# Conditioned attention block followed by convolution and an int8-quantised matrix product

A Trainium2 kernel in raw Bass, and a series of changes to it. Each change is traced through the code, then its result is given.

The kernel handles 2048 rows in two halves of eight 128-row groups, with five engine programs ordered against each other by named semaphores. In each half the sync engine loads `x` into `xin` and weight pieces into `raw`, gpsimd splits every piece into a high and a low part, and the tensor engine forms projections and 32-by-32 scores per sequence. `run_units` then steps through 128 units per half as a software pipeline: V tiles, PV products `VLEAD` steps behind, output products `YLEAD` steps behind. The scalar engine evacuates V tiles into the eight slots of `vt` and PV products into `oh`; the vector engine makes the softmax and adds into `yacc`. A final loop, `run_groups`, does a convolution, quantises each row and multiplies by `qwb`.

## The inputs

The reference program's inputs, by name, type and shape:

~~~text
x: float32 [64, 32, 512]
cond_128: float32 [64, 128]
fside_S_0: float32 [32]
L0_cond_W0: float32 [128, 128]
L0_cond_b0: float32 [128]
L0_cond_W1: float32 [128, 128]
L0_cond_b1: float32 [128]
L0_cond_W2: float32 [128, 8]
L0_cond_b2: float32 [8]
L0_cond_weight: float32 [8, 32, 32, 1]
L0_cond_bias_k: float32 [8, 32]
L0_attn_Wq: float32 [512, 4096]
L0_attn_bq: float32 [4096]
L0_attn_Wk: float32 [512, 4096]
L0_attn_bk: float32 [4096]
L0_attn_Wv: float32 [512, 4096]
L0_attn_bv: float32 [4096]
L0_attn_Wo: float32 [4096, 512]
L0_attn_bo: float32 [512]
L0_attn_gq: float32 [4096]
L0_attn_gk: float32 [4096]
L0_cond2_weight: float32 [32, 8, 9]
L0_cond2_c_weight: float32 [32, 128]
L0_ffn_qweight_t: int8 [512, 512]
L0_ffn_wscale: float32 [512]
L0_ffn_bias: float32 [512]
~~~

## The kernel

This version passes the check below. Parts that the changes do not touch are left out, as marked.

~~~python
from contextlib import ExitStack
import numpy as np
import concourse.bass as bass
from concourse import mybir
BATCH, SEQ, DM = 64, 32, 512
ROWS = BATCH * SEQ
P = 128
QUADS = P // SEQ
GROUPS = ROWS // P
HALVES = 2
HG = GROUPS // HALVES
HROWS = HG * P
CHUNK = 512
CHUNKS = HROWS // CHUNK
HEADS, HD = 32, 128
INNER = HEADS * HD
KT = DM // P
PAIRS = HEADS // 2
PIECE = 2 * KT * HD
VN = 4 * HD
NEXP = 8
CD = 128
TAPS, TPAR = 9, 4
TSETS = -(-TAPS // TPAR)
PAD = TAPS // 2
XW = DM + 2 * PAD
EPS = 1e-6
SCALE = float(HD) ** -0.5
QMAX = 127.0
ROUND = 1.5 * 2.0 ** 23
PACK = {}
_at = 0
for _name, _n in (("cT", BATCH), ("cTq", BATCH), ("w0", HD), ("w1", HD), ("b0", 1), ("b1", 1), ("w2", NEXP),
                  ("b2", NEXP), ("mix", SEQ * NEXP), ("kb", SEQ), ("kbl", SEQ),
                  ("sign", 1), ("pick", NEXP), ("ccw", SEQ), ("fside", 1), ("convw", TSETS * SEQ),
                  ("bq", HEADS), ("bk", HEADS), ("bv", HEADS), ("gq", HEADS), ("gk", HEADS)):
    PACK[_name] = slice(_at, _at + _n)
    _at += _n
PACK_COLS = _at
UNITS = PAIRS * HG
PROJ = 4 * HEADS
PIECES = HEADS + 2 * PAIRS
VTILES = HEADS // 4 * HG
def program(nc, x, pack, rowc, wqk, wvo, qw, out):
    f32, f32r, bf16 = mybir.dt.float32, mybir.dt.float32r, mybir.dt.bfloat16
    i8, i32 = mybir.dt.int8, mybir.dt.int32
    ACT = mybir.ActivationFunctionType
    ALU = mybir.AluOpType
    AX = mybir.AxisListType.X
    x1d = nc.dram_tensor("x1_scratch", (ROWS, DM), f32).ap()
    ctx = ExitStack()
    with ctx:
        def sb(name, shape, dt, stack=ctx):
            return stack.enter_context(nc.sbuf_tensor(name, shape, dt))
        def sem(name):
            return ctx.enter_context(nc.semaphore(name))
# ... lines 57 to 69 left out
        def c_(name):
            return cst[:, PACK[name]]
# ... lines 72 to 111 left out
        SL = 4
        xim = [sb(f"xim{i}", [P, QUADS, XW], f32, ffn) for i in range(SL)]
        xg = [sb(f"xg{i}", [P, DM], f32, ffn) for i in range(SL)]
        qwi = sb("qwi", [P, KT, DM], i8, ffn)
        qwb = sb("qwb", [P, KT, DM], bf16, ffn)
        ident = sb("ident", [P, P], bf16, ffn)
        yc = [sb(f"yc{i}", [P, DM], f32, ffn) for i in range(2)]
        qf = [sb(f"qf{i}", [P, DM], f32, ffn) for i in range(2)]
        qr = [sb(f"qr{i}", [P, DM], f32, ffn) for i in range(2)]
        qb = [sb(f"qb{i}", [P, DM], bf16, ffn) for i in range(2)]
        qT = [sb(f"qTr{i}", [P, KT, P], bf16, ffn) for i in range(2)]
        st = [sb(f"st{i}", [P, 4], f32, ffn) for i in range(SL)]
        zz = [sb(f"zz{i}", [P, DM], f32, ffn) for i in range(2)]
        zo = [sb(f"zo{i}", [P, DM], f32, ffn) for i in range(SL)]
        ffn.close()
        ps = ctx.enter_context(nc.psum_tensor("ps", [P, 8, 512], f32))
        s_cst = sem("s_cst")
        s_rows = sem("s_rows")
        s_x = sem("s_x")
        s_raw = [sem("s_raw0"), sem("s_raw1")]
        s_cut = sem("s_cut")
        s_split = sem("s_split")
        s_init = sem("s_init")
        s_gs = sem("s_gs")
        s_hc = sem("s_hc")
        s_bv = sem("s_bv")
        s_mlp = sem("s_mlp")
        s_gel = sem("s_gel")
# ... lines 140 to 142 left out
        s_mp = sem("s_mp")
        s_mp1 = sem("s_mp1")
        s_mix = sem("s_mix")
        s_bd = sem("s_bd")
        s_bsh = sem("s_bsh")
        s_bdb = sem("s_bdb")
        s_ht = sem("s_ht")
        s_hth = sem("s_hth")
        s_htl = sem("s_htl")
        s_yi = sem("s_yi")
        s_proj = sem("s_proj")
        s_pev = sem("s_pev")
        s_acc = sem("s_acc")
        s_sc = sem("s_sc")
        s_sev = sem("s_sev")
        s_tot = sem("s_tot")
        s_mean = sem("s_mean")
        s_sqrt = sem("s_sqrt")
        s_sm = sem("s_sm")
# ... lines 162 to 181 left out
        s_qT = sem("s_qT")
        s_d = sem("s_d")
        s_xb = sem("s_xb")
        s_z = sem("s_z")
        s_zo = sem("s_zo")
        s_out = [sem(f"s_out{i}") for i in range(SL)]
        VB, Y0, S0, O0 = (0, 1, 6, 7), 2, 4, 4
        def rnd(t):
            return t.bitcast(f32)
        VLEAD = 9
        YLEAD = VLEAD + 1
        FILL, TURN = YLEAD + 2, 4 * HG
        PT = TURN // HG
        TURNS = UNITS // TURN - 1
        def run_units(eng, step):
            for k in range(FILL):
                step(0, k)
            with eng.Fori(0, TURNS) as i:
                for k in range(FILL, FILL + TURN):
                    step(i, k)
            for k in range(FILL, TURN + YLEAD):
                step(TURNS, k)
        def live(i, k):
            return k >= 0 and not (isinstance(i, int) and TURN * i + k >= UNITS)
        def run_groups(eng, step):
            for k in range(2 * SL - 1):
                step(0, k)
            with eng.Fori(0, GROUPS // SL - 2) as i:
                for k in range(2 * SL - 1, 3 * SL - 1):
                    step(i, k)
            for k in range(2 * SL - 1, 3 * SL - 1):
                step(GROUPS // SL - 2, k)
        def there(i, k):
            return k >= 0 and not (isinstance(i, int) and SL * i + k >= GROUPS)
        def products(c):
            n = 4 * SEQ * NEXP
            return prod[:, (c % 2) * n:(c % 2 + 1) * n].rearrange("p (g m e) -> p g m e", g=4, e=NEXP)
        def mix_products(eng, c):
            wide = [P, 4, SEQ, NEXP]
            return eng.tensor_tensor(
                products(c), c_("mix").rearrange("p (o m e) -> p o m e", o=1, e=NEXP).to_broadcast(wide),
                att[:, 4 * c:4 * c + 4, :].rearrange("p g (o e) -> p g o e", o=1).to_broadcast(wide), ALU.mult)
        block = ctx.enter_context(nc.Block())
        @block.sync
        def _(sp):
            sp.dma_start(cst[:], pack).then_inc(s_cst, 16)
            xr = x.rearrange("(h g p) n -> h p g n", h=HALVES, p=P)
            x1r = x1d.rearrange("(h g p) n -> h p g n", h=HALVES, p=P)
            xo = xin.rearrange("p (g n) -> p g n", g=HG)
            for h in range(HALVES):
                if h:
                    sp.wait_ge(s_pt, h * PAIRS)
                sp.dma_start(xo, xr[h]).then_inc(s_x, 16)
                for s in range(2):
                    if h:
                        sp.wait_ge(s_split, h * PIECES + s - 1)
                    sp.dma_start(raw[s][:], wqk[s]).then_inc(s_raw[s], 16)
                if h:
                    sp.wait_ge(s_ya, h * UNITS)
                    sp.dma_start(x1r[h - 1], yacc[:]).then_inc(s_x1, 16)
                with sp.Fori(1, HEADS // 2) as i:
                    for s in range(2):
                        sp.wait_ge(s_split, 2 * i + (h * PIECES + s - 1))
                        sp.dma_start(raw[s][:], wqk[bass.ds(2 * i + s, 1)].rearrange("a p n -> p (a n)")
                                     ).then_inc(s_raw[s], 16)
                with sp.Fori(0, PAIRS) as i:
                    for s in range(2):
                        sp.wait_ge(s_split, 2 * i + (h * PIECES + HEADS + s - 1))
                        sp.dma_start(raw[s][:], wvo[bass.ds(2 * i + s, 1)].rearrange("a p n -> p (a n)")
                                     ).then_inc(s_raw[s], 16)
# ... lines 252 to 254 left out
            def load(g, s):
                for t in range(TPAR):
                    sp.dma_start(xim[s][32 * t:32 * t + 32, :, PAD - t:PAD - t + DM],
                                 chan[bass.ds(g, 1)].rearrange("a i q n -> i (a q) n")).then_inc(s_xim[s], 16)
            def rows_in(g, s):
                sp.dma_start(xg[s][:], rowg[bass.ds(g, 1)].rearrange("a p n -> p (a n)")).then_inc(s_xg[s], 16)
            def result(g, s):
                sp.wait_ge(s_zo, g + 1)
                sp.dma_start(outg[bass.ds(g, 1)].rearrange("a p n -> p (a n)"), zo[s][:]).then_inc(s_out[s], 16)
            sp.wait_ge(s_fin, 1)
            sp.wait_ge(s_x1, 16)
            for c in range(CHUNKS):
                for s in range(c * SL // CHUNKS, (c + 1) * SL // CHUNKS):
                    load(s, s)
                sp.wait_ge(s_ya, HALVES * UNITS - HG + (c + 1) * HG // CHUNKS)
                g = slice(c * HG // CHUNKS, (c + 1) * HG // CHUNKS)
                sp.dma_start(x1r[HALVES - 1][:, g], yacc[:, g]).then_inc(s_x1, 16)
            for s in range(SL):
                rows_in(s, s)
            for s in range(SL):
                sp.wait_ge(s_cv, s + 1)
                load(s + SL, s)
            sp.wait_ge(s_x1, 16 * (HALVES - 1 + CHUNKS))
            with sp.Fori(1, GROUPS // SL - 1) as i:
                for s in range(SL):
                    sp.wait_ge(s_cv, SL * i + s + 1)
                    load(SL * i + s + SL, s)
                    result(SL * i + s - SL, s)
# ... lines 283 to 288 left out
            for s in range(SL):
                sp.wait_ge(s_out[s], 16 * (GROUPS // SL))
        @block.gpsimd
        def _(pool):
            pool.dma_start(rows[:], rowc).then_inc(s_rows, 16)
            nc.gpsimd.memset(ones[:], 1.0).then_inc(s_init, 1)
            nc.gpsimd.memset(bd[:], 0.0).then_inc(s_init, 1)
            nc.gpsimd.memset(rnd(bdb[:]), 0.0).then_inc(s_init, 1)
            nc.gpsimd.memset(rnd(onesr[:]), 1.0).then_inc(s_init, 1)
            def split(h, k, s, n, used, hi, lo):
                if used:
                    pool.wait_ge(*used)
                pool.wait_ge(s_raw[s], 16 * n)
                nc.gpsimd.tensor_tensor(hi, raw[s][:], ones[:, 0:1].to_broadcast([P, PIECE]), ALU.mult
                                        ).then_inc(s_cut, 1)
                pool.wait_ge(s_cut, h * PIECES + k + 1)
                nc.gpsimd.tensor_tensor(lo, raw[s][:], rnd(hi), ALU.subtract).then_inc(s_split, 1)
            pool.wait_ge(s_cst, 16)
            pool.wait_ge(s_att, 6)
            mix_products(nc.gpsimd, 1).then_inc(s_mp1, 1)
            pool.wait_ge(s_init, 4)
            for h in range(HALVES):
                for s in range(2):
                    split(h, s, s, h * (PIECES // 2) + 1, h and (s_v, h * VTILES), w1h[s], w1l[s])
                with pool.Fori(1, HEADS // 2) as i:
                    for s in range(2):
                        split(h, 2 * i + s, s, h * (PIECES // 2) + i + 1, (s_proj, h * PROJ + 8 * i + 4 * (s - 1)),
                              w1h[s], w1l[s])
                def v_weights(n, slot, m, used):
                    c = slice(m * PIECE, (m + 1) * PIECE)
                    split(h, HEADS + 4 * n + 3 + m, 1 - m, h * (PIECES // 2) + HEADS // 2 + 2 * n + 2 + m, used,
                          wv[slot][:, 0, c], wv[slot][:, 1, c])
                def o_weights(i, s, used):
                    piece = 4 * i + 2 + 3 * s
                    split(h, HEADS + piece, s, h * (PIECES // 2) + HEADS // 2 + 2 * i + 2 + s, used,
                          woh[s][:], wol[s][:])
# ... lines 325 to 328 left out
                o_weights(0, 0, h and (s_y, h * UNITS))
                pool.wait_ge(s_sc, h * HEADS + HEADS)
                pool.wait_ge(s_acc, h * PROJ + PROJ)
                for s in range(2):
                    nc.gpsimd.memset(pt[s][:], 0.0).then_inc(s_ptz, 1)
                for m in range(2):
                    v_weights(0, 1, m, (s_proj, (h + 1) * PROJ))
# ... lines 336 to 343 left out
                for s in range(2):
                    split(h, PIECES - 2 + s, s, (h + 1) * (PIECES // 2),
                          (s_y, h * UNITS + HG * (PAIRS - 3 + s)), woh[s][:], wol[s][:])
            pool.wait_ge(s_v, HALVES * VTILES)
            pool.wait_ge(s_pt, HALVES * PAIRS)
            nc.gpsimd.memset(ident[:], 0.0).then_inc(s_init, 1)
            for s in range(SL):
                nc.gpsimd.memset(xim[s][:, :, 0:PAD], 0.0)
                last = nc.gpsimd.memset(xim[s][:, :, DM:XW], 0.0)
            last.then_inc(s_fin, 1)
            pool.wait_ge(s_init, 5)
            nc.gpsimd.affine_select(out=ident[:], in_=ident[:], compare_op=ALU.not_equal, fill=1.0, base=0,
                                    pattern=[[-1, P]], channel_multiplier=1).then_inc(s_fin, 1)
            with pool.Fori(0, GROUPS // SL) as i:
                for s in range(SL):
                    pool.wait_ge(s_xg[s], 16 * i + 16)
                    nc.gpsimd.tensor_tensor(xg[s][:], xg[s][:], rows[:, 2, :], ALU.add).then_inc(s_xb, 1)
        @block.tensor
        def _(pe):
            mm = nc.tensor.matmul
            pe.wait_ge(s_cst, 16)
            mm(ps[:, 4, 0:BATCH], c_("w0"), c_("cT"), start=True, stop=True).then_inc(s_mlp, 1)
            for q in range(QUADS):
                last = mm(ps[32 * q:32 * q + 32, 7, 0:GROUPS], c_("ccw"),
                          c_("cTq")[:, q * GROUPS:(q + 1) * GROUPS], start=True, stop=True,
                          tile_position=(0, 32 * q))
            last.then_inc(s_mlp, 1)
            pe.wait_ge(s_gel, 1)
            mm(ps[:, 5, 0:BATCH], c_("w1"), gel1[:], start=True, stop=True).then_inc(s_mlp, 1)
            pe.wait_ge(s_rep, 1)
            pe.wait_ge(s_init, 4)
            for q in range(QUADS):
                last = mm(ps[32 * q:32 * q + 32, 6, 0:GROUPS * NEXP], ones[:, 0:32],
                          gw[:].rearrange("p (g q) e -> p q g e", q=QUADS)[:, q], start=True, stop=True,
                          tile_position=(0, 32 * q))
            last.then_inc(s_mlp, 1)
            def proj(h, i, s, first):
                pe.wait_ge(s_split, h * PIECES + i + 1)
                for m in range(4):
# ... lines 383 to 387 left out
                    for kt in range(KT):
                        w = slice((m // 2) * KT * HD + kt * HD, (m // 2) * KT * HD + (kt + 1) * HD)
                        for j, (a, b) in enumerate(((w1h, hTh), (w1l, hTh), (w1h, hTl))):
                            last = mm(ps[:, m, :], a[s][:, w], b[:, kt, c * CHUNK:(c + 1) * CHUNK],
                                      start=kt == 0 and j == 0, stop=kt == KT - 1 and j == 2)
                    last.then_inc(s_proj, 1)
            def scores(h, i, s, first):
                pe.wait_ge(s_pev, h * PROJ + 4 * i + 4)
                if not first:
                    pe.wait_ge(s_sev, h * HEADS + i - 1)
                for g in range(HG):
                    for q in range(QUADS):
                        r = slice(g * P + 32 * q, g * P + 32 * q + 32)
                        last = mm(ps[32 * q:32 * q + 32, S0 + s, g * SEQ:(g + 1) * SEQ], qk[0][s][:, r],
                                  qk[1][s][:, r], start=True, stop=True, tile_position=(0, 32 * q))
                last.then_inc(s_sc, 1)
            for h in range(HALVES):
                pe.wait_ge(s_x, 16 * h + 16)
                if h:
                    pe.wait_ge(s_vev, h * VTILES)
                def biased(t):
                    if t == 0:
                        pe.wait_ge(s_bdb, h + 1)
                    c = t // KT
                    mm(ps[:, VB[t % 4], :], onesr[:], bdb[:, 4 * c:4 * c + 4, :].rearrange("p g r -> p (g r)"),
                       start=False, stop=True).then_inc(s_ht, 1)
                for t in range(2 * KT):
                    c, kt = t // KT, t % KT
# ... lines 416 to 443 left out
                for c in range(CHUNKS):
                    pe.wait_ge(s_sev, h * HEADS + HEADS - 1 + c)
                    mm(ps[:, S0 + c, :], ones[:], acc[:, 1, c * CHUNK:(c + 1) * CHUNK], start=True, stop=True)
                for g in range(HG):
                    last = mm(ps[:, 3, g:g + 1], acc[:, 0, g * P:(g + 1) * P], ones[:, 0:1], start=True, stop=True)
                last.then_inc(s_tot, 1)
                def step(i, k):
                    if live(i, k):
                        n, g, four = k // 2, k // 2 % HG, k // (2 * HG)
                        if k == 0:
                            pe.wait_ge(s_split, h * PIECES + HEADS + 2)
                        elif k % (2 * HG) == 0:
                            pe.wait_ge(s_split, h * PIECES + HEADS + 8 * i + 4 * four + 1)
                        if k >= 8 and k % 2 == 0:
                            pe.wait_ge(s_vev, h * VTILES + TURN // 2 * i + n - 3)
                        for kt in (0, 1) if k % 2 == 0 else (2, 3):
                            c = slice(kt * VN, (kt + 1) * VN)
                            for j, (a, b) in enumerate(((hTh, 0), (hTl, 0), (hTh, 1))):
                                last = mm(ps[:, VB[n % 4], :], a[:, kt, g * P:(g + 1) * P], wv[four % 2][:, b, c],
                                          start=kt == 0 and j == 0, stop=kt == KT - 1 and j == 2)
                        if k % 2:
                            last.then_inc(s_v, 1)
                    u = k - VLEAD
                    if live(i, u):
                        s, g = (u // HG) % 2, u % HG
                        pe.wait_ge(s_vev, h * VTILES + TURN // 2 * i + HG * (u // (2 * HG)) + g + 1)
                        if u >= 2:
                            pe.wait_ge(s_ol, h * UNITS + TURN * i + u - 1)
                        if g == 0:
                            pe.wait_ge(s_pt, h * PAIRS + PT * i + u // HG + 1)
                        for hh in range(2):
                            last = mm(ps[:, O0 + u % 2, hh * P:(hh + 1) * P], vt[:, g, (2 * s + hh) * HD:(2 * s + hh + 1) * HD],
                                      pt[s][:, hh, g, :], start=True, stop=True)
                        last.then_inc(s_pv, 1)
                    u = k - YLEAD
                    if live(i, u):
                        s, g = (u // HG) % 2, u % HG
                        if g == 0:
                            n = u // HG
                            last = isinstance(i, int) and PT * i + n == PAIRS - 1
                            pe.wait_ge(s_split, (h + 1) * PIECES if last else
                                       h * PIECES + HEADS + 8 * i + 2 * n + 3 + n % 2)
                        pe.wait_ge(s_ol, h * UNITS + TURN * i + u + 1)
                        if u >= 2:
                            pe.wait_ge(s_ya, h * UNITS + TURN * i + u - 1)
                        for hh in range(2):
                            for j, (a, b) in enumerate(((oh, woh), (ol, woh), (oh, wol))):
                                last = mm(ps[:, Y0 + u % 2, :], a[u % 2][:, hh, :],
                                          b[s][:, hh * DM:(hh + 1) * DM], start=hh == 0 and j == 0,
                                          stop=hh == 1 and j == 2)
                        last.then_inc(s_y, 1)
                run_units(pe, step)
            def group(i, k):
# ... lines 497 to 520 left out
                if there(i, w):
                    pe.wait_ge(s_qT, SL * i + w + 1)
                    if w >= 2:
                        pe.wait_ge(s_z, SL * i + w - 1)
                    elif w == 0:
                        pe.wait_ge(s_qwb, 1)
                    for kt in range(KT):
                        last = mm(ps[:, 6 + w % 2, :], qT[w % 2][:, kt, :], qwb[:, kt, :], start=kt == 0,
                                  stop=kt == KT - 1)
                    last.then_inc(s_d, 1)
            pe.wait_ge(s_ya, HALVES * UNITS)
            pe.wait_ge(s_vev, HALVES * VTILES)
            run_groups(pe, group)
        @block.scalar
        def _(act):
            fn = nc.scalar.activation
            act.wait_ge(s_mlp, 1)
            fn(gel1[:], ps[:, 4, 0:BATCH], ACT.Gelu, bias=c_("b0")).then_inc(s_gel, 1)
            act.wait_ge(s_mlp, 3)
            fn(gel2[:], ps[:, 5, 0:BATCH], ACT.Gelu, bias=c_("b1")).then_inc(s_gel, 1)
            act.wait_ge(s_att, 3)
            fn(att[:], att[:], ACT.Exp).then_inc(s_atx, 1)
            def blocks(h):
                act.wait_ge(s_init, 4)
                if h:
                    act.wait_ge(s_ht, h * 2 * KT)
                for c in range(CHUNKS):
                    act.wait_ge(s_mix, CHUNKS * h + c + 1)
                    for q in range(QUADS):
                        r = slice(32 * q, 32 * q + 32)
                        last = fn(bd[r, 4 * c:4 * c + 4, r], mixT[r, h * HG + 4 * c:h * HG + 4 * c + 4, :], ACT.Copy)
                    last.then_inc(s_bd, 1)
            blocks(0)
            for h in range(HALVES):
# ... lines 555 to 558 left out
                def evac(i, s, j, first):
                    n = 2 * i + s
                    fn(hcur[s][:], hc[:, :, bass.ds(n, 1)].rearrange("p a o -> p (a o)"), ACT.Copy).then_inc(s_hc, 1)
                    act.wait_ge(s_hc, h * HEADS + n + 1)
                    bq, bk, _, g, gb = (hcur[s][:, j:j + 1] for j in range(5))
                    for m in range(4):
# ... lines 565 to 571 left out
                        if m < 2:
                            fn(qk[0][s][:, c], ps[:, m, :], ACT.Identity, bias=gb, scale=g).then_inc(s_pev, 1)
                        else:
                            fn(qk[1][s][:, c], ps[:, m, :], ACT.Identity, bias=bk).then_inc(s_pev, 1)
                act.wait_ge(s_gs, 2)
                evac(0, 0, 0, True)
# ... lines 578 to 581 left out
                act.wait_ge(s_mean, 3 * h + 2)
                fn(mean[:], mean[:], ACT.Sqrt).then_inc(s_sqrt, 1)
                def exps(i, n):
                    act.wait_ge(s_sm, h * 6 * PAIRS + 6 * PT * i + 6 * n + 3)
                    fn(smb[:], sma[:], ACT.Exp).then_inc(s_exp, 1)
                exps(0, 0)
                if h + 1 < HALVES:
                    blocks(h + 1)
                def step(i, k):
                    if k % 2 == 0 and live(i, k - 2):
                        n = (k - 2) // 2
                        act.wait_ge(s_v, h * VTILES + TURN // 2 * i + n + 1)
                        if n >= HG:
                            act.wait_ge(s_pv, h * UNITS + TURN * i + 2 * HG * (n // HG - 1) + HG + n % HG + 1)
                        fn(vt[:, n % HG, :], ps[:, VB[n % 4], :], ACT.Copy).then_inc(s_vev, 1)
                    if live(i, k) and k % HG == 7 and live(i, k + HG):
                        exps(i, k // HG + 1)
                    u = k - VLEAD
                    if live(i, u):
                        s = (u // HG) % 2
                        if u % HG == 0:
                            fn(bvp[s][:], hc[:, 2, bass.ds(2 * PT * i + 2 * (u // HG), 2)], ACT.Copy).then_inc(s_bv, 1)
                            act.wait_ge(s_bv, h * PAIRS + PT * i + u // HG + 1)
                        act.wait_ge(s_pv, h * UNITS + TURN * i + u + 1)
                        if u >= 2:
                            act.wait_ge(s_y, h * UNITS + TURN * i + u - 1)
                        for hh in range(2):
                            last = fn(oh[u % 2][:, hh, :], ps[:, O0 + u % 2, hh * P:(hh + 1) * P], ACT.Identity,
                                      bias=bvp[s][:, hh:hh + 1])
                        last.then_inc(s_oh, 1)
                run_units(act, step)
            act.wait_ge(s_ya, HALVES * UNITS)
            act.dma_start(qwi[:].rearrange("p k n -> p (k n)").bitcast(i32), qw).then_inc(s_qw, 16)
            def group(i, k):
                if k == 2:
                    act.wait_ge(s_qw, 16)
                    fn(qwb[:], qwi[:], ACT.Copy).then_inc(s_qwb, 1)
                if there(i, k):
                    n = SL * i + k
                    act.wait_ge(s_cst, 16)
                    act.wait_ge(s_cv, n + 1)
                    if k >= 2:
                        act.wait_ge(s_q, 6 * n - 6)
                    fn(yc[k % 2][:], ps[:, k % SL, :], ACT.Identity, bias=convb[:, bass.ds(n, 1)]
                       ).then_inc(s_yc, 1)
                v = k - 2
                if there(i, v):
                    act.wait_ge(s_tr, SL * i + v + 1)
                    if v >= 2:
                        act.wait_ge(s_d, SL * i + v - 1)
                    fn(qT[v % 2][:].rearrange("p k r -> p (k r)"), ps[:, 4 + v % 2, 0:256].bitcast(bf16),
                       ACT.Copy).then_inc(s_qT, 1)
            run_groups(act, group)
        @block.vector
        def _(dve):
            tt, ts, stt = nc.vector.tensor_tensor, nc.vector.tensor_scalar, nc.vector.scalar_tensor_tensor
            red = nc.vector.tensor_reduce
            dve.wait_ge(s_cst, 16)
            nc.vector.tensor_copy(hc[:, 0:3, :].rearrange("p a n -> p (a n)"),
                                  cst[:, PACK["bq"].start:PACK["bv"].stop])
            tt(hc[:, 3, :], c_("gq"), c_("gk"), ALU.mult).then_inc(s_gs, 1)
            dve.wait_ge(s_gs, 1)
            tt(hc[:, 4, :], hc[:, 3, :], c_("bq"), ALU.mult).then_inc(s_gs, 1)
            dve.wait_ge(s_mlp, 2)
            ts(convb[:], ps[:, 7, 0:GROUPS], c_("fside"), None, ALU.add)
            dve.wait_ge(s_gel, 2)
            tt(gw[:], gel2[:].rearrange("p (b o) -> p b o", o=1).to_broadcast([P, BATCH, NEXP]),
               c_("w2").rearrange("p (o e) -> p o e", o=1).to_broadcast([P, BATCH, NEXP]), ALU.mult
               ).then_inc(s_rep, 1)
            a3 = amt[:, 0:GROUPS].rearrange("p (g o) -> p g o", o=1).to_broadcast([P, GROUPS, NEXP])
# ... lines 652 to 660 left out
            dve.wait_ge(s_atx, 1)
            red(amt[:, GROUPS:], att[:], AX, ALU.add).then_inc(s_att, 1)
            dve.wait_ge(s_att, 4)
            nc.vector.reciprocal(amt[:, GROUPS:], amt[:, GROUPS:]).then_inc(s_att, 1)
            dve.wait_ge(s_att, 5)
            tt(att[:], att[:], r3, ALU.mult).then_inc(s_att, 1)
            dve.wait_ge(s_att, 6)
            def mixing(c):
                if c == 1:
                    dve.wait_ge(s_mp1, 1)
                else:
                    if c:
                        dve.wait_ge(s_mix, c)
                    mix_products(nc.vector, c).then_inc(s_mp, 1)
                    dve.wait_ge(s_mp, max(1, c))
                red(mixT[:, 4 * c:4 * c + 4, :], products(c), AX, ALU.add).then_inc(s_mix, 1)
            def biases(h):
                if h:
                    dve.wait_ge(s_ht, h * 2 * KT)
                    dve.wait_ge(s_bdb, h)
                share = atts[:, h * HG:(h + 1) * HG].rearrange("p (g o) -> p g o", o=1).to_broadcast([P, HG, SEQ])
                for n, w in enumerate(("kb", "kbl")):
                    last = tt(bsh[:, n], share,
                              c_(w).rearrange("p (o i) -> p o i", o=1).to_broadcast([P, HG, SEQ]), ALU.mult)
                last.then_inc(s_bsh, 1)
                dve.wait_ge(s_bsh, 2 * h + 1)
                for q in range(QUADS):
                    r = slice(32 * q, 32 * q + 32)
                    last = ts(bdb[r, :, r], bsh[r, 0], 1.0, None, ALU.mult)
                last.then_inc(s_bsh, 1)
                dve.wait_ge(s_bsh, 2 * h + 2)
                for q in range(QUADS):
                    r = slice(32 * q, 32 * q + 32)
                    last = stt(bdb[r, :, r], rnd(bdb[r, :, r]), c_("sign")[r], bsh[r, 1], ALU.mult, ALU.add)
                last.then_inc(s_bdb, 1)
            mixing(0)
            tt(attd[:], att[:], c_("pick").rearrange("p (o e) -> p o e", o=1).to_broadcast([P, GROUPS, NEXP]),
               ALU.mult).then_inc(s_att, 1)
            dve.wait_ge(s_att, 7)
            red(atts[:], attd[:], AX, ALU.add).then_inc(s_att, 1)
            dve.wait_ge(s_att, 8)
            dve.wait_ge(s_init, 4)
# ... lines 703 to 705 left out
            for h in range(HALVES):
                for t in range(2 * KT):
                    dve.wait_ge(s_hth, h * 2 * KT + t + 1)
                    d = (slice(None), t % KT, slice((t // KT) * CHUNK, (t // KT + 1) * CHUNK))
                    tt(hTl[d], ps[:, VB[t % 4], :], rnd(hTh[d]), ALU.subtract).then_inc(s_htl, 1)
                if h:
                    dve.wait_ge(s_x1, 16 * h)
                dve.wait_ge(s_x, 16 * h + 16)
                tt(yacc[:], xin.rearrange("p (g n) -> p g n", g=HG),
                   rows[:, 0:1, :].to_broadcast([P, HG, DM]), ALU.add).then_inc(s_yi, 1)
                if h == 0:
                    biases(1)
                    for c in range(CHUNKS, HALVES * CHUNKS):
                        mixing(c)
                def squares(n, first):
                    for m in range(4):
                        a = acc[:, m // 2, (m % 2) * CHUNK:(m % 2 + 1) * CHUNK]
                        dve.wait_ge(s_pev, h * PROJ + 4 * n + m + 1)
                        if first:
                            nc.vector.tensor_copy(a, sq[m][:]).then_inc(s_acc, 1)
                        else:
                            dve.wait_ge(s_acc, h * PROJ + 4 * n + m - 3)
                            tt(a, a, sq[m][:], ALU.add).then_inc(s_acc, 1)
                def score_out(n, s):
                    dve.wait_ge(s_sc, h * HEADS + n + 1)
                    ts(sc[:, bass.ds(n * HG * SEQ, HG * SEQ)], ps[:, S0 + s, 0:HG * SEQ], 1.0, None, ALU.mult
                       ).then_inc(s_sev, 1)
                squares(0, True)
                with dve.Fori(0, HEADS // 2 - 1) as i:
                    squares(2 * i + 1, False)
                    score_out(2 * i, 0)
                    squares(2 * i + 2, False)
                    score_out(2 * i + 1, 1)
                squares(HEADS - 1, False)
                score_out(HEADS - 2, 0)
                score_out(HEADS - 1, 1)
                dve.wait_ge(s_tot, h + 1)
                mk = mean[:, 0:HG * SEQ].rearrange("p (g j) -> p g j", j=SEQ)
                for c in range(CHUNKS):
                    for q in range(QUADS):
                        r = slice(32 * q, 32 * q + 32)
                        ts(mk[r, 4 * c:4 * c + 4, :],
                           ps[r, S0 + c, :].rearrange("p (g r) -> p g r", g=4)[:, :, r],
                           1.0 / INNER, EPS, ALU.mult, ALU.add)
                ts(mean[:, HG * SEQ:], ps[:, 3, 0:HG], 1.0 / INNER, EPS, ALU.mult, ALU.add).then_inc(s_mean, 1)
                dve.wait_ge(s_mean, 3 * h + 1)
                nc.vector.reciprocal(mean[:], mean[:]).then_inc(s_mean, 1)
                dve.wait_ge(s_sqrt, h + 1)
                stt(rr[:], mk, SCALE,
                    mean[:, HG * SEQ:].rearrange("p (g o) -> p g o", o=1).to_broadcast([P, HG, SEQ]),
                    ALU.mult, ALU.mult).then_inc(s_mean, 1)
                dve.wait_ge(s_mean, 3 * h + 3)
                def softmax(i, n, part):
                    b = h * 6 * PAIRS + 6 * PT * i + 6 * n
                    wide = [P, 2 * HG, SEQ]
                    if part == 0:
                        if h or n:
                            dve.wait_ge(s_pt, h * PAIRS + PT * i + n)
                        tt(sma[:].rearrange("p (a g) j -> p a (g j)", a=2),
                           sc[:, bass.ds((PT * i + n) * 2 * HG * SEQ, 2 * HG * SEQ)
# ... lines 766 to 775 left out
                    elif part == 4:
                        dve.wait_ge(s_exp, h * PAIRS + PT * i + n + 1)
                        red(smr[:], smb[:], AX, ALU.add).then_inc(s_sm, 1)
                    elif part == 5:
                        dve.wait_ge(s_sm, b + 4)
                        nc.vector.reciprocal(smr[:], smr[:]).then_inc(s_sm, 1)
                        dve.wait_ge(s_sm, b + 5)
                        tt(sma[:], smb[:], smr[:].rearrange("p (g o) -> p g o", o=1).to_broadcast(wide),
                           ALU.mult).then_inc(s_sm, 1)
                    elif part == 6:
                        dve.wait_ge(s_sm, b + 6)
# ... lines 787 to 795 left out
                def step(i, k):
                    u = k - VLEAD
                    if live(i, u):
                        dve.wait_ge(s_oh, h * UNITS + TURN * i + u + 1)
                        for hh in range(2):
                            last = stt(ol[u % 2][:, hh, :], ps[:, O0 + u % 2, hh * P:(hh + 1) * P],
                                       c_("bv")[:, bass.ds(2 * PT * i + 2 * (u // HG) + hh, 1)],
                                       rnd(oh[u % 2][:, hh, :]), ALU.add, ALU.subtract)
                        last.then_inc(s_ol, 1)
                    u = k - YLEAD
                    if live(i, u):
                        dve.wait_ge(s_y, h * UNITS + TURN * i + u + 1)
                        tt(yacc[:, u % HG, :], yacc[:, u % HG, :], ps[:, Y0 + u % 2, :], ALU.add
                           ).then_inc(s_ya, 1)
                    u = k - 4
                    if live(i, u) and live(i, u + HG - u % HG):
                        softmax(i, u // HG + 1, u % HG)
                run_units(dve, step)
            def group(i, k):
                if there(i, k):
# ... lines 816 to 818 left out
                    dve.wait_ge(s_yc, n + 1)
                    red(am, a[:], AX, ALU.max, apply_absolute_value=True).then_inc(s_q, 1)
                    dve.wait_ge(s_q, 6 * n + 1)
                    ts(guarded, am, 1.0 / QMAX, 1e-12, ALU.mult, ALU.max).then_inc(s_q, 1)
                    ts(isc, am, 1.0 / QMAX, None, ALU.mult)
                    dve.wait_ge(s_q, 6 * n + 2)
                    nc.vector.reciprocal(inv, guarded).then_inc(s_q, 1)
                    dve.wait_ge(s_q, 6 * n + 3)
                    ts(b[:], a[:], inv, QMAX, ALU.mult, ALU.min).then_inc(s_q, 1)
                    dve.wait_ge(s_q, 6 * n + 4)
                    ts(qr[k % 2][:], b[:], -QMAX, ROUND, ALU.max, ALU.add).then_inc(s_q, 1)
                    dve.wait_ge(s_q, 6 * n + 5)
                    if k >= 2:
                        dve.wait_ge(s_tr, n - 1)
                    ts(qb[k % 2][:], qr[k % 2][:], -ROUND, None, ALU.add).then_inc(s_q, 1)
                w = k - 3
                if there(i, w):
# ... lines 836 to 841 left out
                    if w >= SL:
                        dve.wait_ge(s_out[w % SL], 16 * i + 16 * (w // SL))
                    tt(zo[w % SL][:], zz[w % 2][:], xg[w % SL][:], ALU.add).then_inc(s_zo, 1)
            run_groups(dve, group)
def kernel(x, cond_128, fside_S_0, L0_cond_W0, L0_cond_b0, L0_cond_W1, L0_cond_b1, L0_cond_W2, L0_cond_b2,
# ... lines 847 to 863 left out
    a[:, PACK["mix"]] = np.tile(mix.reshape(SEQ, -1), (QUADS, 1))
# ... lines 865 to 868 left out
    a[:, PACK["kb"]] = np.tile(kb, (QUADS, 1))
    a[:, PACK["kbl"]] = np.tile(kbl, (QUADS, 1))
# ... lines 871 to 873 left out
    a[:, PACK["pick"]] = np.tile(pick, (QUADS, 1))
    sign = np.zeros((SEQ, 1), f)
    sign[0:NEXP], sign[NEXP:2 * NEXP] = 1.0, -1.0
    a[:, PACK["sign"]] = np.tile(sign, (QUADS, 1))
    a[:, PACK["ccw"]] = np.asarray(L0_cond2_c_weight).T
    a[:, PACK["fside"]] = np.tile(np.asarray(fside_S_0), QUADS)[:, None]
# ... lines 880 to 905 left out
    aps = [nc.dram_tensor(k, v.shape, mybir.dt.from_np(v.dtype), kind="ExternalInput").ap()
           for k, v in arrays.items()]
    out = nc.dram_tensor("out", (ROWS, DM), mybir.dt.float32, kind="ExternalOutput").ap()
# ... lines 909 to 912 left out
~~~

## The check

Each version is built for the chip and then run in the instruction-level simulator with its race detector on. The run must end, and the outputs must be finite and agree with the reference within bounds. A version can fail by a data race (a PSUM bank conflict among them), a semaphore race, a deadlock, NaN or inf, wrong values, a read of memory that it has not written, or a refusal by the build. The simulator fills memory that was never written with NaN and refuses most reads of bytes that still belong to an earlier tile.

## Change 1, to the kernel above

This one passes the check and is taken as given; a later change starts from it.

~~~diff
--- before.py
+++ after.py
@@ -472,8 +472,9 @@
                         if g == 0:
                             pe.wait_ge(s_pt, h * PAIRS + PT * i + u // HG + 1)
                         for hh in range(2):
-                            last = mm(ps[:, O0 + u % 2, hh * P:(hh + 1) * P], vt[:, g, (2 * s + hh) * HD:(2 * s + hh + 1) * HD],
-                                      pt[s][:, hh, g, :], start=True, stop=True)
+                            d = slice((2 * s + hh) * HD, (2 * s + hh + 1) * HD)
+                            last = mm(ps[:, O0 + u % 2, hh * P:(hh + 1) * P], vt[:, g, d], pt[s][:, hh, g, :],
+                                      start=True, stop=True)
                         last.then_inc(s_pv, 1)
                     u = k - YLEAD
                     if live(i, u):
~~~

## Change 2, on top of change 1

This one passes the check and is taken as given; some later changes start from it.

~~~diff
--- before.py
+++ after.py
@@ -125,6 +125,7 @@
         zo = [sb(f"zo{i}", [P, DM], f32, ffn) for i in range(SL)]
         ffn.close()
         ps = ctx.enter_context(nc.psum_tensor("ps", [P, 8, 512], f32))
+        s_net = sem("s_net")
         s_cst = sem("s_cst")
         s_rows = sem("s_rows")
         s_x = sem("s_x")
@@ -529,6 +530,7 @@
                         last = mm(ps[:, 6 + w % 2, :], qT[w % 2][:, kt, :], qwb[:, kt, :], start=kt == 0,
                                   stop=kt == KT - 1)
                     last.then_inc(s_d, 1)
+            pe.wait_ge(s_cst, 16)
             pe.wait_ge(s_ya, HALVES * UNITS)
             pe.wait_ge(s_vev, HALVES * VTILES)
             run_groups(pe, group)
@@ -601,7 +603,8 @@
                     if live(i, u):
                         s = (u // HG) % 2
                         if u % HG == 0:
-                            fn(bvp[s][:], hc[:, 2, bass.ds(2 * PT * i + 2 * (u // HG), 2)], ACT.Copy).then_inc(s_bv, 1)
+                            fn(bvp[s][:], hc[:, 2, bass.ds(2 * PT * i + 2 * (u // HG), 2)], ACT.Copy
+                               ).then_inc(s_bv, 1)
                             act.wait_ge(s_bv, h * PAIRS + PT * i + u // HG + 1)
                         act.wait_ge(s_pv, h * UNITS + TURN * i + u + 1)
                         if u >= 2:
~~~

## Change 3, to the kernel above

~~~diff
--- before.py
+++ after.py
@@ -188,7 +188,7 @@
         VB, Y0, S0, O0 = (0, 1, 6, 7), 2, 4, 4
         def rnd(t):
             return t.bitcast(f32)
-        VLEAD = 9
+        VLEAD = 11
         YLEAD = VLEAD + 1
         FILL, TURN = YLEAD + 2, 4 * HG
         PT = TURN // HG
@@ -588,8 +588,8 @@
                 if h + 1 < HALVES:
                     blocks(h + 1)
                 def step(i, k):
-                    if k % 2 == 0 and live(i, k - 2):
-                        n = (k - 2) // 2
+                    if k % 2 == 0 and live(i, k - 4):
+                        n = (k - 4) // 2
                         act.wait_ge(s_v, h * VTILES + TURN // 2 * i + n + 1)
                         if n >= HG:
                             act.wait_ge(s_pv, h * UNITS + TURN * i + 2 * HG * (n // HG - 1) + HG + n % HG + 1)
@@ -728,8 +728,12 @@
                             tt(a, a, sq[m][:], ALU.add).then_inc(s_acc, 1)
                 def score_out(n, s):
                     dve.wait_ge(s_sc, h * HEADS + n + 1)
-                    ts(sc[:, bass.ds(n * HG * SEQ, HG * SEQ)], ps[:, S0 + s, 0:HG * SEQ], 1.0, None, ALU.mult
-                       ).then_inc(s_sev, 1)
+                    for q in range(QUADS):
+                        r = slice(32 * q, 32 * q + 32)
+                        last = ts(sc[r, bass.ds(n * HG * SEQ, HG * SEQ)].rearrange("p (g j) -> p g j", g=HG),
+                                  ps[r, S0 + s, :].rearrange("p (g a j) -> p g a j", g=HG, a=2)[:, :, q % 2, :],
+                                  1.0, None, ALU.mult)
+                    last.then_inc(s_sev, 1)
                 squares(0, True)
                 with dve.Fori(0, HEADS // 2 - 1) as i:
                     squares(2 * i + 1, False)
~~~

The change raises `VLEAD` to 11, evacuates V tiles two steps later, and makes `score_out` copy each quadrant from alternating 32-column blocks of the score bank. Two things are to be checked: whether each `vt` tile is evacuated before the scalar engine waits on a `s_pv` count that needs it, and whether the columns `score_out` reads are those where `scores` writes each quadrant's products.

In step k the tensor engine computes PV unit u = k - 11. Unit u = 16f + g is the first to need V tile 8f + g, and it comes in step 16f + g + 11. The scalar engine evacuates that tile in step 16f + 2g + 4. For g = 7 both are step 16f + 18, and inside a scalar step the evacuation stands before the `s_pv` wait; smaller g leaves 7 - g steps of slack. The first place holds.

`scores` writes `g * SEQ:(g + 1) * SEQ` for g = 0 to 7, so each head fills columns 0 to 255 of bank `S0 + s`. The new `score_out` views all 512 columns as eight blocks of 64 and takes columns 64g + 32(q % 2) onward. For quadrant 0 and g = 4 that is 256 to 287.

Before the first `score_out(2 * i, 0)`, the printed writers of bank 4 are that head's scores and the `w0` matmul into `0:BATCH`. The full-bank matmul of `acc` waits for `s_sev` at 31 or more. So the first copy reads PSUM that nothing has written. Blocks 1 to 3 are wrong besides, holding other groups' products, but the unwritten columns belong to the same first instruction.

Verdict: it reads memory that it has not written, or goes out of bounds.

Result: the version read memory that it had not written, or went out of bounds.

~~~text
RuntimeError: Attempt to read data for psum tensor ps (id: 1) accessed memory that's partially uninitialized
~~~

## Change 4, on top of change 2

~~~diff
--- before.py
+++ after.py
@@ -31,8 +31,8 @@
 PACK = {}
 _at = 0
 for _name, _n in (("cT", BATCH), ("cTq", BATCH), ("w0", HD), ("w1", HD), ("b0", 1), ("b1", 1), ("w2", NEXP),
-                  ("b2", NEXP), ("mix", SEQ * NEXP), ("kb", SEQ), ("kbl", SEQ),
-                  ("sign", 1), ("pick", NEXP), ("ccw", SEQ), ("fside", 1), ("convw", TSETS * SEQ),
+                  ("b2", NEXP), ("ccw", SEQ), ("mix", SEQ * NEXP), ("kb", SEQ), ("kbl", SEQ),
+                  ("sign", 1), ("pick", NEXP), ("fside", 1), ("convw", TSETS * SEQ),
                   ("bq", HEADS), ("bk", HEADS), ("bv", HEADS), ("gq", HEADS), ("gk", HEADS)):
     PACK[_name] = slice(_at, _at + _n)
     _at += _n
@@ -150,7 +150,6 @@
         s_ht = sem("s_ht")
         s_hth = sem("s_hth")
         s_htl = sem("s_htl")
-        s_yi = sem("s_yi")
         s_proj = sem("s_proj")
         s_pev = sem("s_pev")
         s_acc = sem("s_acc")
@@ -225,7 +224,9 @@
         block = ctx.enter_context(nc.Block())
         @block.sync
         def _(sp):
-            sp.dma_start(cst[:], pack).then_inc(s_cst, 16)
+            early = PACK["mix"].start
+            sp.dma_start(cst[:, 0:early], pack[:, 0:early]).then_inc(s_net, 16)
+            sp.dma_start(cst[:, early:], pack[:, early:]).then_inc(s_cst, 16)
             xr = x.rearrange("(h g p) n -> h p g n", h=HALVES, p=P)
             x1r = x1d.rearrange("(h g p) n -> h p g n", h=HALVES, p=P)
             xo = xin.rearrange("p (g n) -> p g n", g=HG)
@@ -362,7 +363,7 @@
         @block.tensor
         def _(pe):
             mm = nc.tensor.matmul
-            pe.wait_ge(s_cst, 16)
+            pe.wait_ge(s_net, 16)
             mm(ps[:, 4, 0:BATCH], c_("w0"), c_("cT"), start=True, stop=True).then_inc(s_mlp, 1)
             for q in range(QUADS):
                 last = mm(ps[32 * q:32 * q + 32, 7, 0:GROUPS], c_("ccw"),
@@ -716,7 +717,7 @@
                     dve.wait_ge(s_x1, 16 * h)
                 dve.wait_ge(s_x, 16 * h + 16)
                 tt(yacc[:], xin.rearrange("p (g n) -> p g n", g=HG),
-                   rows[:, 0:1, :].to_broadcast([P, HG, DM]), ALU.add).then_inc(s_yi, 1)
+                   rows[:, 0:1, :].to_broadcast([P, HG, DM]), ALU.add)
                 if h == 0:
                     biases(1)
                     for c in range(CHUNKS, HALVES * CHUNKS):
~~~

The change moves `ccw` earlier in `PACK`, loads `cst` by two DMAs signalling `s_net` and `s_cst`, starts the tensor engine on `s_net`, and removes `s_yi`. Two things are to be checked: whether every reader of `cst` is ordered after the DMA that fills its columns, and whether the writes of `yacc` stay ordered before its later accesses without `s_yi`.

`PACK` now runs `cT` 0–63, `cTq` 64–127, `w0` 128–255, `w1` 256–383, `b0`, `b1`, `w2`, `b2`, then `ccw` 402–433, and `mix` starts at 434. The tensor engine waits `s_net` at 16 and reads `w0`, `cT`, `ccw`, `cTq` and `w1`, all below 434. The scalar engine reads `b0` after `s_mlp` 1 and `b1` after `s_mlp` 3; the vector engine reads `w2` after `s_mlp` 2. Matmuls behind the `s_net` wait raise those counts, so these early columns have landed. `mix`, `bq` to `gk`, `fside`, `kb` and `pick` are read behind `s_cst` at 16, which the second DMA supplies. Every printed reader is ordered.

No printed line waits on `s_yi`. The vector queue is strict FIFO (the Trainium skill, "PSUM — Partial Sum Buffer"), so the starting write of `yacc` precedes the `ol` instructions that raise `s_ol`. The tensor engine waits `s_ol` before raising `s_y`, and the vector engine waits `s_y` before each addition to `yacc`. The stores wait on `s_ya`, and half 1's starting write waits `s_x1` at 16. The order of `yacc` stands without `s_yi`.

Verdict: it passes the check.

Result: the version passed the check.

## Change 5, to the kernel above

~~~diff
--- before.py
+++ after.py
@@ -396,10 +396,10 @@
                 if not first:
                     pe.wait_ge(s_sev, h * HEADS + i - 1)
                 for g in range(HG):
-                    for q in range(QUADS):
-                        r = slice(g * P + 32 * q, g * P + 32 * q + 32)
-                        last = mm(ps[32 * q:32 * q + 32, S0 + s, g * SEQ:(g + 1) * SEQ], qk[0][s][:, r],
-                                  qk[1][s][:, r], start=True, stop=True, tile_position=(0, 32 * q))
+                    for q in range(QUADS // 2):
+                        r = slice(g * P + 64 * q, g * P + 64 * q + 64)
+                        last = mm(ps[64 * q:64 * q + 64, S0 + s, 64 * g:64 * g + 64], qk[0][s][:, r],
+                                  qk[1][s][:, r], start=True, stop=True, tile_position=(0, 64 * q))
                 last.then_inc(s_sc, 1)
             for h in range(HALVES):
                 pe.wait_ge(s_x, 16 * h + 16)
@@ -728,8 +728,12 @@
                             tt(a, a, sq[m][:], ALU.add).then_inc(s_acc, 1)
                 def score_out(n, s):
                     dve.wait_ge(s_sc, h * HEADS + n + 1)
-                    ts(sc[:, bass.ds(n * HG * SEQ, HG * SEQ)], ps[:, S0 + s, 0:HG * SEQ], 1.0, None, ALU.mult
-                       ).then_inc(s_sev, 1)
+                    for q in range(QUADS):
+                        r = slice(32 * q, 32 * q + 32)
+                        last = ts(sc[r, bass.ds(n * HG * SEQ, HG * SEQ)].rearrange("p (g j) -> p g j", g=HG),
+                                  ps[r, S0 + s, :].rearrange("p (g a j) -> p g a j", g=HG, a=2)[:, :, q % 2, :],
+                                  1.0, None, ALU.mult)
+                    last.then_inc(s_sev, 1)
                 squares(0, True)
                 with dve.Fori(0, HEADS // 2 - 1) as i:
                     squares(2 * i + 1, False)
~~~

The change computes scores in 64-by-64 blocks, two per group, and has `score_out` copy one 32-column half of each block per quadrant. Two things are to be checked: whether the half chosen by `q % 2` holds each quadrant's products within its own sequence, and whether the one `s_sev` increment after four copies covers all reads of the bank before it is rewritten.

A matmul's output partitions follow the columns of its stationary operand, here `qk[0][s][:, r]`, and its output columns follow `qk[1][s][:, r]`. With 64 rows in `r`, block q of group g puts two sequences on partitions 64q to 64q + 63, and the keys of the same two in columns 64g to 64g + 63. Eight groups fill 512 columns, exactly one 2 KiB bank. Quadrant 2q + b holds sequence 2q + b, whose own keys are columns 64g + 32b onward. `score_out` picks half `q % 2` of its quadrant index, which is b. It stores them at g * 32 + j of the head's slice of `sc`, so each quadrant receives its own sequence's products.

The four copies stand on the vector queue, and `last` is the fourth. Vector instructions run in strict FIFO (the Trainium skill, "PSUM — Partial Sum Buffer"), so its completion follows the three earlier reads. Before head i rewrites bank `S0 + s`, the tensor engine waits `s_sev` at `h * HEADS + i - 1`. The bank's previous head is i - 2, whose copies give increment i - 1. One increment per head covers all four reads.

Verdict: it passes the check.

Result: the version passed the check.

## Change 6, on top of change 2

~~~diff
--- before.py
+++ after.py
@@ -31,8 +31,8 @@
 PACK = {}
 _at = 0
 for _name, _n in (("cT", BATCH), ("cTq", BATCH), ("w0", HD), ("w1", HD), ("b0", 1), ("b1", 1), ("w2", NEXP),
-                  ("b2", NEXP), ("mix", SEQ * NEXP), ("kb", SEQ), ("kbl", SEQ),
-                  ("sign", 1), ("pick", NEXP), ("ccw", SEQ), ("fside", 1), ("convw", TSETS * SEQ),
+                  ("b2", NEXP), ("ccw", SEQ), ("mix", SEQ * NEXP), ("kb", SEQ), ("kbl", SEQ),
+                  ("sign", 1), ("pick", NEXP), ("fside", 1), ("convw", TSETS * SEQ),
                   ("bq", HEADS), ("bk", HEADS), ("bv", HEADS), ("gq", HEADS), ("gk", HEADS)):
     PACK[_name] = slice(_at, _at + _n)
     _at += _n
@@ -150,7 +150,6 @@
         s_ht = sem("s_ht")
         s_hth = sem("s_hth")
         s_htl = sem("s_htl")
-        s_yi = sem("s_yi")
         s_proj = sem("s_proj")
         s_pev = sem("s_pev")
         s_acc = sem("s_acc")
@@ -225,7 +224,9 @@
         block = ctx.enter_context(nc.Block())
         @block.sync
         def _(sp):
-            sp.dma_start(cst[:], pack).then_inc(s_cst, 16)
+            early = PACK["mix"].start
+            sp.dma_start(cst[:, 0:early], pack[:, 0:early]).then_inc(s_net, 16)
+            sp.dma_start(cst[:, early:], pack[:, early:]).then_inc(s_cst, 16)
             xr = x.rearrange("(h g p) n -> h p g n", h=HALVES, p=P)
             x1r = x1d.rearrange("(h g p) n -> h p g n", h=HALVES, p=P)
             xo = xin.rearrange("p (g n) -> p g n", g=HG)
@@ -362,7 +363,7 @@
         @block.tensor
         def _(pe):
             mm = nc.tensor.matmul
-            pe.wait_ge(s_cst, 16)
+            pe.wait_ge(s_net, 16)
             mm(ps[:, 4, 0:BATCH], c_("w0"), c_("cT"), start=True, stop=True).then_inc(s_mlp, 1)
             for q in range(QUADS):
                 last = mm(ps[32 * q:32 * q + 32, 7, 0:GROUPS], c_("ccw"),
@@ -530,7 +531,6 @@
                         last = mm(ps[:, 6 + w % 2, :], qT[w % 2][:, kt, :], qwb[:, kt, :], start=kt == 0,
                                   stop=kt == KT - 1)
                     last.then_inc(s_d, 1)
-            pe.wait_ge(s_cst, 16)
             pe.wait_ge(s_ya, HALVES * UNITS)
             pe.wait_ge(s_vev, HALVES * VTILES)
             run_groups(pe, group)
@@ -716,7 +716,7 @@
                     dve.wait_ge(s_x1, 16 * h)
                 dve.wait_ge(s_x, 16 * h + 16)
                 tt(yacc[:], xin.rearrange("p (g n) -> p g n", g=HG),
-                   rows[:, 0:1, :].to_broadcast([P, HG, DM]), ALU.add).then_inc(s_yi, 1)
+                   rows[:, 0:1, :].to_broadcast([P, HG, DM]), ALU.add)
                 if h == 0:
                     biases(1)
                     for c in range(CHUNKS, HALVES * CHUNKS):
~~~

The change splits the `cst` load over `s_net` and `s_cst`, reorders `PACK`, removes `s_yi`, and leaves the tensor engine without a wait on `s_cst`. Two things are to be checked: whether tensor-engine reads of columns from `mix` onward are ordered after the second DMA through other semaphores, and whether the columns before `mix` hold every operand the first matmuls read.

With the late wait gone, the tensor engine has no `s_cst` wait of its own. It does pass `pe.wait_ge(s_rep, 1)` early on. `s_rep` is raised by the vector instruction that writes `gw`, and the vector program begins with `dve.wait_ge(s_cst, 16)`. The DMA of `cst[:, early:]` supplies exactly 16, so `s_rep` at 1 implies that the columns from `mix` onward have landed. `run_groups(pe, group)` comes after that wait, and after `s_ya` at 256, which the vector engine also raises. Any tensor read of late columns there is ordered.

Ahead of `s_rep` the printed tensor reads of `cst` are `w0`, `cT`, `ccw`, `cTq` and `w1`. In the new `PACK` these occupy columns 128–255, 0–63, 402–433, 64–127 and 256–383, and `mix` starts at 434. All lie in the DMA that raises `s_net` by 16, for which `pe.wait_ge(s_net, 16)` waits. `b0`, `b1` and `w2`, read by the scalar and vector engines, follow through `s_mlp`.

No printed line waits on `s_yi`; each addition to `yacc` waits on `s_y`, behind `ol` instructions queued after the starting write. Both places hold.

Verdict: it passes the check.

Result: the version passed the check.

## Change 7, to the kernel above

This one passes the check and is taken as given; later changes start from it.

~~~diff
--- before.py
+++ after.py
@@ -188,7 +188,7 @@
         VB, Y0, S0, O0 = (0, 1, 6, 7), 2, 4, 4
         def rnd(t):
             return t.bitcast(f32)
-        VLEAD = 9
+        VLEAD = 11
         YLEAD = VLEAD + 1
         FILL, TURN = YLEAD + 2, 4 * HG
         PT = TURN // HG
@@ -588,8 +588,8 @@
                 if h + 1 < HALVES:
                     blocks(h + 1)
                 def step(i, k):
-                    if k % 2 == 0 and live(i, k - 2):
-                        n = (k - 2) // 2
+                    if k % 2 == 0 and live(i, k - 4):
+                        n = (k - 4) // 2
                         act.wait_ge(s_v, h * VTILES + TURN // 2 * i + n + 1)
                         if n >= HG:
                             act.wait_ge(s_pv, h * UNITS + TURN * i + 2 * HG * (n // HG - 1) + HG + n % HG + 1)
~~~

## Change 8, on top of change 7

~~~diff
--- before.py
+++ after.py
@@ -188,7 +188,7 @@
         VB, Y0, S0, O0 = (0, 1, 6, 7), 2, 4, 4
         def rnd(t):
             return t.bitcast(f32)
-        VLEAD = 11
+        VLEAD = 9
         YLEAD = VLEAD + 1
         FILL, TURN = YLEAD + 2, 4 * HG
         PT = TURN // HG
~~~

The change sets `VLEAD` back to 9, with `YLEAD` and `FILL` following, while the scalar engine's V evacuation keeps its four-step lag. Two things are to be checked: whether `run_units` still covers every unit once with the new `FILL`, and whether the `s_vev` count that each `s_pv` matmul needs is reached before the scalar engine waits on that matmul.

With `VLEAD` at 9, `YLEAD` is 10 and `FILL` is 12. `run_units` does 12 steps, then 3 turns of 32, then k = 12 to 41 of the last turn. That is 12 + 96 + 30 = 138 = `UNITS` + `YLEAD`, and the turns join without gaps. Every unit is covered once.

The scalar engine evacuates tile n in step 2n + 4, while unit 16f + g, first reader of tile 8f + g, runs in step 16f + g + 9. The evacuation's step is earlier or equal only for g up to 5. In step 14 the scalar engine evacuates tile 5, `s_vev` becomes 6, and unit 5 brings `s_pv` to 6.

In step 15 the tensor engine comes to unit 6 and waits for `s_vev` at 7. Tile 6 is evacuated in scalar step 16. Step 15 is odd, so the scalar engine evacuates nothing there and waits for unit 6, `s_pv` at 7. The tensor engine needs the seventh evacuation, which stands behind the scalar engine's wait for the seventh PV matmul, which stands behind the tensor engine's wait. With both counts at 6 neither can move.

Verdict: it deadlocks.

Result: the version deadlocked.

~~~text
DeadlockException: Deadlock detected!
simulate(): machine quiescent with 8 timeline(s) still parked — deadlock:
  Core 0: PE waits for ACT, ACT waits for PE.
  The program has branches, so an instruction said to be still to come may never run.
  Core 0: PE is stuck at I-1808 (EventSemaphore, just before kernel.py:475): s_vev (Sem138) is 6 and must be >= 7. ACT I-5681 (Activation, kernel.py:596) adds 1 on each pass of its loop, and ACT is stuck in that loop at I-5719; 59 more instructions would add to it.
  Core 0: ACT is stuck at I-5719 (EventSemaphore, just before kernel.py:609): s_pv (Sem139) is 6 and must be >= 7. PE I-1741 (Matmult, kernel.py:475) adds 1 on each pass of its loop, and PE is stuck in that loop at I-1808; 124 more instructions would add to it.
[cut]
~~~
